# Gated expert feed-forward residual followed by masked additive-attention pooling over tokens

A Trainium2 kernel in raw Bass, and a series of changes to it. Each change is traced through the code, then its result is given.

For each weight tile and batch, PE forms the gate and up projections with a seven-product scheme on 2 x 2 blocks, each product run in three passes over `hi` and `lo` float32r parts. ACT and Pool round the `hi` parts, ACT applies Silu, DVE and Pool compute the `lo` remainders, and the down projection accumulates in the four PSUM banks `acc[d][t]` until `add_acc` adds them into `xT`. Weights arrive by DMA into the two slots of `raw` and `raw_d` and are split into rings of six tiles. The second layer scores `xT` with a tanh attention and pools it. Each engine has its own queue, and only counting semaphores such as `gu_split`, `gu_hi_done`, `xT_copied` and `p_done` order one engine against another.

## The inputs

The reference program's inputs, by name, type and shape:

~~~text
x: float32 [2, 1024, 256]
fside_Bx8_0: float32 [2, 8]
condB_sharedgateprob: float32 [2]
itok_B_0_2: int32 [2]
L0_cond_Wg: float32 [8, 256, 1024]
L0_cond_Wu: float32 [8, 256, 1024]
L0_cond_Wd: float32 [8, 1024, 256]
L0_cond_Sg: float32 [256, 1024]
L0_cond_Su: float32 [256, 1024]
L0_cond_Sd: float32 [1024, 256]
L1_cond_W1: float32 [256, 64]
L1_cond_b1: float32 [64]
L1_cond_v: float32 [64]
~~~

## The kernel

This version passes the check below. Parts that the changes do not touch are left out, as marked.

~~~python
from contextlib import ExitStack
from math import prod
import concourse.bass as bass
from concourse import mybir
F32 = mybir.dt.float32
F32R = mybir.dt.float32r
I32 = mybir.dt.int32
ALU = mybir.AluOpType
ACT = mybir.ActivationFunctionType
AX_X = mybir.AxisListType.X
P = 128
BANK = 512
NEG_INF = -1e30
XQ = {1: 0, 2: 1, 7: 2, 6: 3, 4: 4, 5: 5, 3: 6}
WQ = {1: 0, 2: 1, 3: 2, 5: 3, 7: 4, 6: 5, 4: 6}
NP = 7
def cond_resid_kernel(nc, x, fside, shared_gate, prompt_type, Wg, Wu, Wd, Sg, Su, Sd, W1, b1, v, out):
    B, S, D = x.shape
    E, _, F = Wg.shape
    A = W1.shape[1]
    KD = D // P
    NT = S // BANK
    NJ = S // P
    NEXP = E + 1
    FT = F // P
    CHUNK = 4
    FIRST = 8
    LAST = 12
    PAIR = 2
    LAG = 2
    HB = LAG + 1
    RING = 6
    RAWS = 2
    JB = BANK // D
    NB = NJ // JB
    PIECE = 2
    XA = D + 2
    LANES = (0, 32, 64)
    LANE = 32
    tiles = [(e, f) for e in range(NEXP) for f in range(FT)]
    uses, groups, turn_of = [], [], {}
    def turn(b, numbers):
        for k, n in enumerate(numbers):
            turn_of.setdefault(n, k)
            groups.append((b, n, k == 0, k == len(numbers) - 1))
    while tiles:
        size = FIRST if not uses else LAST if len(tiles) == LAST else CHUNK
        now, tiles = tiles[:size], tiles[size:]
        n0 = len(uses)
        uses += now + now[:-RING]
        turn(0, range(n0, n0 + size))
        turn(1, range(max(n0, n0 + size - RING), len(uses)))
    NU, NG = len(uses), len(groups)
    final_group = [max(i for i, g in enumerate(groups) if g[1] == n) for n in range(NU)]
    first_group = [min(i for i, g in enumerate(groups) if g[1] == n) for n in range(NU)]
    first_of_b = [min(i for i, g in enumerate(groups) if g[0] == b) for b in range(B)]
    round_at = {}
    for n in range(3, NU):
        at = n - 3
        if n >= RING:
            at = max(first_group[n] - 7 + min(turn_of[n], CHUNK - 1), max(round_at) + 1, final_group[n - RING])
        assert at <= first_group[n] - 2 and at not in round_at
        round_at[at] = n
    end_of_b = [max(i for i, g in enumerate(groups) if g[0] == b) for b in range(B)]
    acc_before = [sum(g[3] for g in groups[:i]) for i in range(NG)]
    acc_of_b = [acc_before[end_of_b[b]] + 1 for b in range(B)]
    x_dram = x.rearrange("b (h j p) d -> b h p j d", p=P, j=PIECE)
    out_dram = out.rearrange("b (h j p) d -> b h p j d", p=P, j=PIECE)
    with ExitStack() as ctx:
        base = (nc.sbuf_base + 511) // 512 * 512
        cursor = [base]
        def place(name, shape, dt, offset):
            return nc.alloc_sbuf_tensor_at(name, shape, dt, offset=offset)
        def sb(name, shape, dt=F32):
            offset = cursor[0]
            cursor[0] += (prod(shape[1:]) * 4 + 31) // 32 * 32
            return place(name, shape, dt, offset)
        def bank(name):
            return ctx.enter_context(nc.psum_tensor(name, [P, BANK], F32))
        def sem(name):
            return ctx.enter_context(nc.semaphore(name))
        xT = sb("xT", [P, B, KD, S])
        l1_at = []
        xs_hi, xs_lo = [], []
        for b in range(B):
            l1_at.append(cursor[0])
            xs_hi.append(sb(f"xs_hi{b}", [P, NP, BANK], F32R))
            xs_lo.append(sb(f"xs_lo{b}", [P, NP, BANK], F32R))
            cursor[0] = l1_at[b] + 5 * S * 4 + (NJ * XA * 4 + 511) // 512 * 512 + S * 4
        s_tmp = [place(f"s_tmp{n}", [P, BANK], F32, l1_at[n // 2] + (2 * NP + n % 2) * BANK * 4) for n in range(4)]
        raw = sb("raw", [P, RAWS, 8, PAIR * P])
        raw_d = sb("raw_d", [P, RAWS, PAIR, D])
        wd_hi = sb("wd_hi", [P, RING, D], F32R)
        wd_lo = sb("wd_lo", [P, RING, D], F32R)
        wq_hi = sb("wq_hi", [P, RING // 2, NP, P], F32R)
# ... lines 96 to 261 left out
        def dve_steps(b, *names):
            for name in names:
                DVE_L1[name, b] = len(DVE_L1) + 1
        HEAD = 2
        BLOCKS = ("blkmax", "diag", "before", "after")
        JOINS = ("bias", "max1", "max2")
        CARRIED = ("carg", "earg", "cmax")
        EDIAG = tuple(f"ediag{at}" for at in LANES)
        MAXIMA = ("neg", "negr", "negl", "neg0", "neg1")
# ... lines 271 to 276 left out
        COL = e_ps[:, 0:NJ]
        ROW = [ps[:, 0:P] for ps in (g_ps, acc[0][NT - 1])]
        BLK = [ps[:, 0:NJ] for ps in (e_ps, acc[1][NT - 1])]
        MAXB = [[e_ps, e_ps], [acc[d][NT - 1] for d in range(KD)]]
        SUM = [ps[:, 0:XA] for ps in (v_ps[0], g_ps)]
        POOLED = [v_ps[1], *(acc[d][0] for d in range(KD)), v_ps[0]]
        def weights(n):
            hi, lo = (wq_hi, wq_lo) if n % RING < RING // 2 else (wq_hi2, wq_lo2)
            return hi[:, n % RING % (RING // 2)], lo[:, n % RING % (RING // 2)]
        CONST_STEPS = 2 * NT + 2 + 4 + 2 + 1 + 3 + 1 + 1 + 1 + 1 + 6 + 3 + 3 + B * (2 + 4 + 6 + 3)
        SQ = {5: 0, 7: 1, 6: 2, 3: 3}
        BLOCK = {1: (0, 0), 2: (0, 1), 4: (1, 1)}
        ROUNDED = ((1, 2, 4, 7, 6, 5, 3), (1, 2, 7, 6, 4, 5, 3))
        COPIED = (1, 4, 2)
        def sum_of(b, q):
            if b == 0:
                return {7: acc[0][1], 5: v_ps[1], 6: acc[0][0], 3: acc[1][0]}[q][:]
            return s_tmp[SQ[q]][:]
        def x_source(b, q):
            if q in SQ:
                return sum_of(b, q)
            t, k = BLOCK[q]
            return xT[:, b, k, t * BANK:(t + 1) * BANK] if b else acc[k][t][:]
        def h_of(t, i):
            return h1[:] if t else v_ps[i % 2][:]
        block = ctx.enter_context(nc.Block())
        def load_w(queue, m, w, tiles, rows, sem):
            e, f = uses[m * PAIR]
            n = len(tiles)
            s, at, cols = m % RAWS, tiles[0] * P, slice((f + tiles[0]) * P, (f + tiles[0] + n) * P)
            queue.dma_start(raw[:, s, rows, at:at + n * P],
                            w[e % E][:, cols].rearrange("(k p) f -> p k f", p=P)).then_inc(sem, 16)
        def load_gu(queue, m):
            g, u = (Wg, Wu) if uses[m * PAIR][0] < E else ([Sg], [Su])
            load_w(queue, m, g, range(PAIR), slice(1, 3), staged_g[m % RAWS])
            load_w(queue, m, u, range(PAIR), slice(0, 4, 3), staged_u[m % RAWS])
        def load_d(queue, m):
            e, f = uses[m * PAIR]
            d = Wd[e] if e < E else Sd
            queue.dma_start(raw_d[:, m % RAWS, :, :],
                            d[f * P:(f + PAIR) * P, :].rearrange("(j p) d -> p j d", p=P)).then_inc(staged_d[m % RAWS], 16)
        def load_x(queue, b, i):
            queue.dma_start(x_nat[:, b, i * PIECE:(i + 1) * PIECE, :], x_dram[b, i]).then_inc(x_loaded[b][i], 16)
        @block.sync
        def _(sp):
# ... lines 322 to 340 left out
            for m in range(RAWS, NU // PAIR):
                sp.wait_ge(gu_split, (m - RAWS + 1) * PAIR)
                load_gu(sp, m)
                sp.wait_ge(d_split, (m - RAWS + 1) * PAIR)
                load_d(sp, m)
            for b in range(B):
# ... lines 347 to 351 left out
        def _(pool):
            steps = [0]
            t_steps = [0]
            def const(ins):
                steps[0] += 1
                ins.then_inc(const_step, 1)
                pool.wait_ge(const_step, steps[0])
            def t_made(ins):
                t_steps[0] += 1
                ins.then_inc(t_step, 1)
                pool.wait_ge(t_step, t_steps[0])
            nc.gpsimd.memset(zero[:], 0.0).then_inc(ones_ready, 1)
            nc.gpsimd.memset(ones[:], 1.0).then_inc(ones_ready, 1)
            pool.wait_ge(ones_ready, 2)
            nc.gpsimd.affine_select(out=ident[:], in_=ones[:], compare_op=ALU.is_equal, fill=0.0, base=0,
                                    pattern=[[1, P]], channel_multiplier=-1).then_inc(ident_ready, 1)
            def split(src, hi, lo, n, hi_done, hi_count, lo_done):
                nc.gpsimd.tensor_tensor(hi, src, zero[:, 0:1].unsqueeze(2).broadcast_to([P, n, P]),
                                        ALU.add).then_inc(hi_done, 1)
                pool.wait_ge(hi_done, hi_count)
                nc.gpsimd.tensor_tensor(lo, src, hi.bitcast(F32), ALU.subtract).then_inc(lo_done, 1)
            def combine(s, cols):
                w = raw[:, s, :, cols]
# ... lines 375 to 379 left out
            def split_d(n):
                s, j = n // PAIR % RAWS, n % PAIR
                if j == 0:
                    pool.wait_ge(staged_d[s], (n // PAIR // RAWS + 1) * 16)
                if n >= RING:
                    pool.wait_ge(down_done[1], final_group[n - RING] + 1)
                nc.gpsimd.tensor_tensor(wd_hi[:, n % RING, :], raw_d[:, s, j, :], zero[:, 0:1].broadcast_to([P, D]),
                                        ALU.add).then_inc(d_hi_done, 1)
                pool.wait_ge(d_hi_done, n + 1)
                nc.gpsimd.tensor_tensor(wd_lo[:, n % RING, :], raw_d[:, s, j, :], wd_hi[:, n % RING, :].bitcast(F32),
                                        ALU.subtract).then_inc(d_split, 1)
            def combine_pair(m):
                s = m % RAWS
                if m:
                    pool.wait_ge(staged_g[s], (m // RAWS + 1) * 16)
                    pool.wait_ge(staged_u[s], (m // RAWS + 1) * 16)
                    combine(s, slice(0, PAIR * P))
                    return
                hi, lo = weights(0)
                w = raw[:, s, :, 0:P]
                pool.wait_ge(first_g, 16)
                split(w[:, 1:3, :], hi[:, 0:2, :], lo[:, 0:2, :], 2, gu0_hi_done, 1, gu0_split)
                pool.wait_ge(first_u, 16)
                combine(s, slice(0, P))
                split(w[:, 3:8, :], hi[:, 2:NP, :], lo[:, 2:NP, :], NP - 2, gu_hi_done, 1, gu_split)
                pool.wait_ge(staged_g[s], 16)
                pool.wait_ge(staged_u[s], 16)
                combine(s, slice(P, PAIR * P))
            def constants():
# ... lines 409 to 429 left out
            def flags():
                pool.wait_ge(l1_loaded, (2 + 2 * NT) * 16)
                const(nc.gpsimd.tensor_copy(ptype[:], ptype_i[:]))
                const(nc.gpsimd.tensor_scalar(is_pre[:], ptype[:], 0.0, None, ALU.is_equal))
# ... lines 434 to 437 left out
                for flag, w in ((f_before, w_before), (f_after, w_after), (f_self, w_self)):
                    const(nc.gpsimd.tensor_scalar(flag[:], w[:], 1.0, -NEG_INF, ALU.subtract, ALU.mult))
                const(nc.gpsimd.tensor_tensor(cnt_slope[:], w_before[:], w_after[:], ALU.subtract))
                const(nc.gpsimd.tensor_scalar(cnt_rest[:], w_after[:], float(S - 1), None, ALU.mult))
                const(nc.gpsimd.tensor_tensor(cnt_rest[:], cnt_rest[:], w_self[:], ALU.add))
            def masks(b):
# ... lines 444 to 454 left out
                for m in (mask[:, b, :], blk_mask[:, b, :], blk_mask_to[:, b, :]):
                    const(nc.gpsimd.tensor_scalar(m, m, 1.0, -NEG_INF, ALU.subtract, ALU.mult))
            def make_gates():
                pool.wait_ge(gates_loaded, 2 * 16)
                nc.gpsimd.tensor_scalar(sg_rest[:], sg[:], -1.0, 1.0, ALU.mult, ALU.add).then_inc(gate_step, 1)
                nc.gpsimd.tensor_copy(gates[:, :, E:NEXP], sg[:].unsqueeze(2)).then_inc(gate_step, 1)
                pool.wait_ge(gate_step, 2)
                nc.gpsimd.tensor_tensor(gates[:, :, 0:E], probs[:], sg_rest[:].unsqueeze(2).broadcast_to([P, B, E]),
                                        ALU.mult).then_inc(gate_step, 1)
            EXTRA = {13: constants, 17: flags, 21: lambda: masks(0), 25: lambda: masks(1)}
            combine_pair(0)
            for n in range(NU):
                if n in EXTRA:
                    EXTRA[n]()
                if n % PAIR == 0 and n + PAIR < NU:
                    combine_pair(n // PAIR + 1)
                if n == 0:
                    make_gates()
                split_d(n)
            assert steps[0] == CONST_STEPS
            for b in range(B):
                pool.wait_ge(p_done[3], end_of_b[b] + 1)
                nc.gpsimd.memset(x1[b][:, :, D:XA], 1.0).then_inc(x1_ones, 1)
                nc.gpsimd.memset(e_diag[b][:], 0.0).then_inc(diag_zeroed, 1)
        @block.scalar
        def _(act):
            load_x(act, 0, 1)
            load_w(act, 0, Wg, (0,), slice(1, 3), first_g)
            load_w(act, 0, Wu, (0,), slice(0, 4, 3), first_u)
            act.wait_ge(ones_ready, 2)
            nc.scalar.activation(warm[:], zero[:], ACT.Silu).then_inc(warm_done, 1)
            def copy_xT(b, *blocks):
                for t, k in blocks:
                    act.wait_ge(xT_done, (b * NT + t) * KD + k + 1)
                    nc.scalar.activation(xT[:, b, k, t * BANK:(t + 1) * BANK], acc[k][t][:],
                                         ACT.Copy).then_inc(xT_copied, 1)
            def round_x(b, q):
                if q in SQ:
                    act.wait_ge(s_done[b], SQ[q] + 1)
                elif b == 0:
                    act.wait_ge(xT_done, BLOCK[q][0] * KD + BLOCK[q][1] + 1)
                nc.scalar.activation(xs_hi[b][:, XQ[q], :], x_source(b, q), ACT.Copy).then_inc(xs_hi_done[b], 1)
            def round_w(n):
                act.wait_ge(t_step, 3 * (n // PAIR + 2 if n >= PAIR else n + 1))
                if n >= RING:
                    act.wait_ge(p_done[3], final_group[n - RING] + 1)
                elif n >= RING // 2:
                    act.wait_ge(xT_done, B * KD * NT)
                s, j = n // PAIR % RAWS, n % PAIR
                part = slice(2 if n == 1 else 0, NP)
                nc.scalar.activation(weights(n)[0][:, part, :], raw[:, s, 1 + part.start:8, j * P:(j + 1) * P],
                                     ACT.Copy).then_inc(gu_hi_done, 1)
            def seed(i):
                act.wait_ge(p_done[1], i + 1)
# ... lines 509 to 513 left out
            def gate_first(i):
                act.wait_ge(p_done[2], i + 1)
                if i >= 2:
                    act.wait_ge(h_done[0], i - 1)
                nc.scalar.activation(silu0[:, i % 2, :], g_ps[:], ACT.Silu).then_inc(silu0_done, 1)
            def keep_p7(i):
                act.wait_ge(p_done[7], i + 1)
                if i:
                    act.wait_ge(up1_done, i)
                nc.scalar.activation(p7_sb[:], e_ps[:], ACT.Copy).then_inc(p7_copied, 1)
            def keep_v(i):
                act.wait_ge(p_done[6], i + 1)
                if i:
                    act.wait_ge(gate1_done, i)
                nc.scalar.activation(v_part[:], v_ps[i % 2][:], ACT.Copy).then_inc(v_copied, 1)
            def gate_second(i):
                act.wait_ge(gate1_done, i + 1)
                if i:
                    act.wait_ge(h_done[1], i)
                nc.scalar.activation(silu1[:], gate1[:], ACT.Silu).then_inc(silu1_done, 1)
            def round_h(t, i):
                act.wait_ge(h_done[t], i + 1)
                if i >= HB:
                    act.wait_ge(down_done[t], i - HB + 1)
                nc.scalar.activation(h_hi[t][:, i % HB, :], h_of(t, i), ACT.Copy).then_inc(h_hi_done[t], 1)
            def tanh(b):
                act.wait_ge(attn_done, b + 1)
                nc.scalar.activation(attnT[b][:], e_ps[:], ACT.Tanh, bias=b1_sb[:, 0:1]).then_inc(tanh_done, 1)
            def copy_col(b):
                act.wait_ge(col_done, b + 1)
                n = len(LANES)
                nc.scalar.activation(score_col[:, b, 0:n * LANE].rearrange("p (n j) -> p n j", j=LANE)[:, :, 0:NJ],
                                     COL.unsqueeze(1).broadcast_to([P, n, NJ]), ACT.Copy).then_inc(col_ready, 1)
            def copy_row(b):
                act.wait_ge(row_done, b + 1)
                nc.scalar.activation(row[b][:], ROW[b], ACT.Copy).then_inc(row_copied, 1)
                nc.scalar.activation(row_self[b][:], ROW[b], ACT.Identity,
                                     bias=f_self[:, b:b + 1]).then_inc(row_copied, 1)
            def copy_max(n):
                act.wait_ge(max_done, n + 1)
                nc.scalar.activation(carry[0][:, n * BANK:(n + 1) * BANK], MAXB[0][n][:],
                                     ACT.Copy).then_inc(max_copied, 1)
            def copy_x1(b, *banks):
                for n in banks:
                    act.wait_ge(x1_done, b * NB + n + 1)
                    nc.scalar.activation(x1[b][:, n * JB:(n + 1) * JB, 0:D],
                                         X1[b][n][:].rearrange("p (j d) -> p j d", d=D),
                                         ACT.Copy).then_inc(x1_copied, 1)
            def exp_blocks(b):
                act.wait_ge(dve_l1, DVE_L1["earg", b])
                nc.scalar.activation(e_blk[:, b, :], e_blk[:, b, :], ACT.Exp).then_inc(e_done, 1)
            def copy_sum(b):
                act.wait_ge(sum_done, b + 1)
                nc.scalar.activation(blk_sum[:, b, :], SUM[b], ACT.Copy).then_inc(sum_rounded, 1)
# ... lines 568 to 579 left out
            def round_carry(b, n):
                half = slice(n * BANK, (n + 1) * BANK)
                act.wait_ge(carry_exp, b * NJ + (n + 1) * BANK // P)
                act.wait_ge(max_done, (b + 1) * NT)
                nc.scalar.activation(carry_r[b][:, half], carry[b][:, half], ACT.Copy).then_inc(carry_rounded, 1)
            def exp_probs(b, blocks):
                act.wait_ge(col_ready, b + 1)
                for j in blocks:
                    act.wait_ge(dve_l1, DVE_L1[f"parg{j * P // BANK}", b])
                    nc.scalar.activation(probT[b][:, j, :], probT[b][:, j, :], ACT.Exp,
                                         bias=score_col[:, b, j:j + 1]).then_inc(prob_done, 1)
            def first_bank(k):
                if k == 0:
                    tanh(0)
                elif k == 1:
                    copy_col(0)
                elif k == 2:
                    copy_x1(0, 0)
                elif k == 4:
                    copy_x1(0, 3)
                elif k in (5, 6):
                    copy_max(k - 5)
            def second_bank(k):
                if k == 1:
                    copy_row(0)
                elif k in (2, 3):
                    copy_x1(0, k - 1)
            round_x(0, 1)
            round_x(0, 2)
            act.wait_ge(xs_split[0], 1)
            copy_xT(0, BLOCK[1])
            copy_xT(0, BLOCK[4])
            act.wait_ge(xs_split[0], 2)
            copy_xT(0, BLOCK[2])
            seed(0)
            round_x(0, 4)
            round_x(0, 7)
            act.wait_ge(staged_g[0], 16)
            nc.scalar.activation(weights(1)[0][:, 0:2, :], raw[:, 0, 1:3, P:PAIR * P], ACT.Copy).then_inc(gu1_hi_done, 1)
            gate_first(0)
            round_x(0, 6)
            act.wait_ge(s_done[0], SQ[6] + 1)
            round_x(0, 5)
            keep_p7(0)
            round_x(0, 3)
            keep_v(0)
            round_w(1)
            ROUND_X1 = {3: (1, 2), 4: (7, 6), 5: (4, 5), 6: (3,)}
            for i in range(NG):
                if i + 1 < NG:
                    seed(i + 1)
                gate_second(i)
                first_bank(i - L1_AT)
                if i == 0:
                    round_w(2)
                if i + 1 < NG:
                    gate_first(i + 1)
                round_h(1, i)
                if i + 1 < NG:
                    keep_p7(i + 1)
                round_h(0, i)
                if i + 1 < NG:
                    keep_v(i + 1)
                second_bank(i - L1_AT)
                if i < NT:
                    copy_xT(1, (i, 0), (i, 1))
                if i in round_at:
                    round_w(round_at[i])
                for q in ROUND_X1.get(i, ()):
                    round_x(1, q)
            exp_blocks(0)
            exp_carry(0, range(NJ))
            for n in range(NT):
                round_carry(0, n)
            exp_probs(0, range(NJ))
            tanh(1)
            copy_col(1)
            copy_row(1)
            copy_sum(0)
            copy_x1(1, 0, 1)
            exp_blocks(1)
            copy_x1(1, 2, 3)
# ... lines 662 to 669 left out
        def _(dve):
            nc.vector.memset(blank[:].bitcast(F32), 0.0).then_inc(blank_ready, 1)
            def half_of(b, t, k):
                return xT[:, b, k, t * BANK:(t + 1) * BANK]
            def combine_x(b, q):
                a11, a12, a21, a22 = (half_of(b, t, k) for t in range(NT) for k in range(KD))
                if b:
                    dve.wait_ge(xs_split[0], NP)
                dst = sum_of(b, q)
                if q == 5:
                    ins = nc.vector.scalar_tensor_tensor(out=dst, in0=a21 if b else acc[0][1][:], scalar=-1.0, in1=a22,
                                                         op0=ALU.mult, op1=ALU.subtract)
                elif q == 7:
                    ins = nc.vector.tensor_tensor(dst, a11, a21 if b else acc[0][1][:], ALU.subtract)
                elif q == 6:
                    dve.wait_ge(s_done[b], SQ[5] + 1)
                    ins = nc.vector.scalar_tensor_tensor(out=dst, in0=sum_of(b, 5), scalar=-1.0, in1=a11,
                                                         op0=ALU.mult, op1=ALU.subtract)
                else:
                    dve.wait_ge(s_done[b], SQ[6] + 1)
                    ins = nc.vector.tensor_tensor(dst, a12, sum_of(b, 6), ALU.subtract)
                ins.then_inc(s_done[b], 1)
            def rest_x(b, q):
                dve.wait_ge(xs_hi_done[b], ROUNDED[b].index(q) + 1)
                if b == 0 and q == 4:
                    dve.wait_ge(xT_copied, COPIED.index(q) + 1)
                nc.vector.tensor_tensor(xs_lo[b][:, XQ[q], :], x_source(b, q),
                                        xs_hi[b][:, XQ[q], :].bitcast(F32), ALU.subtract).then_inc(xs_split[b], 1)
            def rest_w(n):
                dve.wait_ge(gu_hi_done, n + 1)
                hi, lo = weights(n)
                s, j = n // PAIR % RAWS, n % PAIR
                part = slice(2 if n == 1 else 0, NP)
                nc.vector.tensor_tensor(lo[:, part, :], raw[:, s, 1 + part.start:8, j * P:(j + 1) * P],
                                        hi[:, part, :].bitcast(F32), ALU.subtract).then_inc(gu_split, 1)
            rest_x(0, 1)
            rest_x(0, 2)
            dve.wait_ge(xT_done, KD + 1)
            nc.vector.tensor_copy(half_of(0, 1, 0), acc[0][1][:]).then_inc(xT_own, 1)
            dve.wait_ge(xT_copied, COPIED.index(4) + 1)
            combine_x(0, 5)
            dve.wait_ge(xT_own, 1)
            combine_x(0, 7)
            combine_x(0, 6)
            rest_x(0, 7)
            dve.wait_ge(xs_hi_done[0], ROUNDED[0].index(6) + 1)
            dve.wait_ge(xT_copied, COPIED.index(2) + 1)
            combine_x(0, 3)
            for q in (6, 4):
                rest_x(0, q)
            dve.wait_ge(gu1_hi_done, 1)
            nc.vector.tensor_tensor(weights(1)[1][:, 0:2, :], raw[:, 0, 1:3, P:PAIR * P],
                                    weights(1)[0][:, 0:2, :].bitcast(F32), ALU.subtract).then_inc(gu1_split, 1)
            rest_x(0, 5)
            rest_w(1)
            rest_x(0, 3)
            COMBINE_X1 = {2: (5, 7), 3: (6,), 4: (3,)}
            REST_X1 = {4: (1,), 5: (2, 7), 6: (6, 4), 7: (5, 3)}
            dve.wait_ge(gate_step, 3)
            def gate_of(i):
                b, n = groups[i][:2]
                e = uses[n][0]
                return gates[:, b, e:e + 1]
            def second_gate(i):
                dve.wait_ge(p_done[4], i + 1)
                dve.wait_ge(v_copied, i + 1)
                if i:
                    dve.wait_ge(silu1_done, i)
                nc.vector.tensor_tensor(gate1[:], e_ps[:], v_part[:], ALU.add).then_inc(gate1_done, 1)
            def second_up(i):
                dve.wait_ge(p_done[5], i + 1)
                dve.wait_ge(p7_copied, i + 1)
                nc.vector.tensor_tensor(up1[:], v_ps[i % 2][:], p7_sb[:], ALU.add).then_inc(up1_done, 1)
            def hidden_second(i):
                dve.wait_ge(silu1_done, i + 1)
                dve.wait_ge(up1_done, i + 1)
                if i:
                    dve.wait_ge(h_split[1], i)
                nc.vector.scalar_tensor_tensor(out=h1[:], in0=silu1[:], scalar=gate_of(i), in1=up1[:],
                                               op0=ALU.mult, op1=ALU.mult).then_inc(h_done[1], 1)
            def hidden_first(i):
                dve.wait_ge(silu0_done, i + 1)
                dve.wait_ge(p_done[3], i + 1)
                nc.vector.scalar_tensor_tensor(out=v_ps[i % 2][:], in0=silu0[:, i % 2, :], scalar=gate_of(i),
                                               in1=v_ps[i % 2][:], op0=ALU.mult, op1=ALU.mult).then_inc(h_done[0], 1)
            def rest_h(t, i):
                dve.wait_ge(h_hi_done[t], i + 1)
                nc.vector.tensor_tensor(h_lo[t][:, i % HB, :], h_of(t, i), h_hi[t][:, i % HB, :].bitcast(F32),
                                        ALU.subtract).then_inc(h_split[t], 1)
            def add_acc(t, i):
                b = groups[i][0]
                half = slice(t * BANK, (t + 1) * BANK)
                dve.wait_ge(down_done[t], i + 1)
                for d in range(KD):
                    nc.vector.tensor_tensor(xT[:, b, d, half], acc[d][t][:], xT[:, b, d, half],
                                            ALU.add).then_inc(acc_read[t], 1)
            counted = [0]
            def step_done(name, b, ins):
                counted[0] += 1
                assert DVE_L1[name, b] == counted[0], (name, b)
                ins.then_inc(dve_l1, 1)
            def after_step(name, b):
                dve.wait_ge(dve_l1, DVE_L1[name, b])
# ... lines 773 to 823 left out
            def prob_args(b, n):
                dve.wait_ge(max_done, b * NT + n + 1)
                if b == 0:
                    dve.wait_ge(max_copied, n + 1)
                k = BANK // P
                step_done(f"parg{n}", b, nc.vector.tensor_tensor(
                    probT[b][:, n * k:(n + 1) * k, :], MAXB[b][n][:].rearrange("p (j q) -> p j q", q=P),
                    mask[:, b, :].unsqueeze(1).broadcast_to([P, k, P]), ALU.add))
# ... lines 832 to 838 left out
            def rest_carry(b, n):
                half, rows = slice(n * BANK, (n + 1) * BANK), slice(LANES[2], LANES[2] + LANE)
                dve.wait_ge(carry_rounded, b * NT + n + 1)
                nc.vector.tensor_tensor(carry_r[b][rows, half], carry[b][rows, half],
                                        carry_r[b][rows, half].bitcast(F32), ALU.subtract).then_inc(carry_done, 1)
            def rest_sum(b):
                rows = slice(LANES[1], LANES[1] + LANE)
                dve.wait_ge(sum_rounded, b + 1)
                nc.vector.tensor_tensor(blk_sum[rows, b, :], SUM[b][rows, :], blk_sum[rows, b, :].bitcast(F32),
                                        ALU.subtract).then_inc(sum_copied, 1)
            def finish(b, blocks):
                for j in blocks:
                    ps = POOLED[j % len(POOLED)]
                    dve.wait_ge(pool_done, b * NJ + j + 1)
                    step_done(f"den{j}", b, nc.vector.tensor_tensor(den[:, b, j:j + 1], ps[:, D:D + 1],
# ... lines 854 to 860 left out
            def second_layer(k):
                if k == 1:
                    dve.wait_ge(const_step, CONST_STEPS)
                    block_maxima(0)
                elif k == 2:
                    max_joins(0)
                elif k == 3:
                    negative_maxima(0)
                elif k == 4:
                    for n in range(NT):
                        spread_out(0, n)
            def second_layer_bank(k):
                if k == 3:
                    carried_maxima(0)
                elif k in (5, 6):
                    prob_args(0, k - 5)
            for i in range(NG):
                second_gate(i)
                if i >= NT and i - 1 in round_at:
                    rest_w(round_at[i - 1])
                second_up(i)
                if i > LAG and groups[i - LAG - 1][3]:
                    add_acc(1, i - LAG - 1)
                hidden_second(i)
                second_layer_bank(i - L1_AT)
                if i >= LAG and groups[i - LAG][3]:
                    add_acc(0, i - LAG)
                hidden_first(i)
                if i < NT:
                    rest_w(i + 2)
                rest_h(1, i)
                rest_h(0, i)
                second_layer(i - L1_AT)
                if i == 2:
                    dve.wait_ge(xT_copied, len(BLOCK) + KD * NT)
                for q in COMBINE_X1.get(i, ()):
                    combine_x(1, q)
                for q in REST_X1.get(i, ()):
                    rest_x(1, q)
            block_weights(0)
            add_acc(0, NG - 1)
            add_acc(1, NG - 1)
            for n in range(NT):
                rest_carry(0, n)
            block_maxima(1)
# ... lines 906 to 912 left out
            for n in range(NT):
                prob_args(1, n)
            half = len(POOLED)
            finish(0, range(half))
            rest_carry(1, 0)
# ... lines 918 to 923 left out
        def _(pe):
            def transpose_x(b, *halves):
                n = NJ // NT
                for t in halves:
                    for k in range(KD):
                        for j in range(n):
                            if k == 0 and j % PIECE == 0:
                                pe.wait_ge(x_loaded[b][(t * n + j) // PIECE], 16)
                            mm = nc.tensor.transpose(acc[k][t][:, j * P:(j + 1) * P],
                                                     x_nat[:, b, t * n + j, k * P:(k + 1) * P], ident[:])
                        mm.then_inc(xT_done, 1)
            def keep_busy(n, *banks):
                for k in range(n):
                    nc.tensor.matmul(banks[k % len(banks)][:], blank[:, 0:P], blank[:], start=True, stop=True)
            def three_pass(ps, w_hi, w_lo, a_hi, a_lo, start, stop):
                nc.tensor.matmul(ps, w_hi, a_hi, start=start, stop=False, skip_group_check=True)
                nc.tensor.matmul(ps, w_lo, a_hi, start=False, stop=False, skip_group_check=True)
                return nc.tensor.matmul(ps, w_hi, a_lo, start=False, stop=stop, skip_group_check=True)
# ... lines 942 to 948 left out
            def gate_start(i):
# ... lines 950 to 954 left out
                elif i == first_group[n]:
                    pe.wait_ge(gu_split, n + 1)
                if i:
                    pe.wait_ge(silu0_done, i)
                if i - 2 in bank_users and bank_users[i - 2][1]:
                    pe.wait_ge(*bank_users[i - 2][1])
                product(1, i, g_ps, True)
            def gate_end(i):
                pe.wait_ge(seeded, i + 1)
                product(2, i, g_ps, False)
            def p7(i):
                if i < 2:
                    pe.wait_ge(gu_split, i + 1)
                if i:
                    pe.wait_ge(gate1_done, i)
                if i - 1 in bank_users:
                    pe.wait_ge(*bank_users[i - 1][0])
                product(7, i, e_ps, True)
            def p6(i):
                product(6, i, v_ps[i % 2], False)
            def p4(i):
                pe.wait_ge(p7_copied, i + 1)
                product(4, i, e_ps, False)
            def p5(i):
                pe.wait_ge(v_copied, i + 1)
                product(5, i, v_ps[i % 2], False)
            def p3(i):
                pe.wait_ge(up1_done, i + 1)
                product(3, i, v_ps[i % 2], False)
            def down(t, i):
                b, n, first, end = groups[i]
                if i == first_group[n]:
                    pe.wait_ge(d_split, n + 1)
                if first and acc_before[i]:
                    pe.wait_ge(acc_read[t], KD * acc_before[i])
                elif first:
                    pe.wait_ge(xT_copied, len(BLOCK) + KD * NT)
                pe.wait_ge(h_split[t], i + 1)
                for d in range(KD):
                    cols = slice(d * P, (d + 1) * P)
                    mm = three_pass(acc[d][t][:], wd_hi[:, n % RING, cols], wd_lo[:, n % RING, cols],
                                    h_hi[t][:, i % HB, :], h_lo[t][:, i % HB, :], first, end)
                mm.then_inc(down_done[t], 1)
            def attn(b):
                for t in range(NT):
                    pe.wait_ge(acc_read[t], KD * acc_of_b[b])
                    for k in range(KD):
                        mm = nc.tensor.matmul(e_ps[:], W1_sb[:, k, (1 - t) * A:(1 - t) * A + P],
                                              xT[:, b, k, t * BANK:(t + 1) * BANK], start=t == 0 and k == 0,
                                              stop=t == NT - 1 and k == KD - 1, skip_group_check=True)
                mm.then_inc(attn_done, 1)
            def score_cols(b):
                pe.wait_ge(tanh_done, b + 1)
                n = NJ // NT
                for j in range(n):
                    mm = nc.tensor.matmul(COL[:, j::n], attnT[b][:, j * P:(j + 1) * P], v_sb[:], start=True, stop=True)
                mm.then_inc(col_done, 1)
            def score_rows(b):
                pe.wait_ge(col_ready, b + 1)
                nc.tensor.transpose(ROW[b], score_col[:, b, :], ident[:]).then_inc(row_done, 1)
            def spread_blocks(b):
                pe.wait_ge(dve_l1, DVE_L1["diag", b])
                nc.tensor.matmul(BLK[b], ones[0:NJ, :], blk_max_diag[:, b, :], start=True,
                                 stop=True).then_inc(blk_done, 1)
            def spread_maxima(b, n):
                pe.wait_ge(dve_l1, DVE_L1[f"neg{n}", b])
                nc.tensor.matmul(MAXB[b][n][:], ones[0:2 * LANE, :].bitcast(F32R),
                                 neg_max[b][:, n * BANK // P:(n + 1) * BANK // P, :],
                                 start=True, stop=True).then_inc(max_done, 1)
            def transpose_x1(b, *banks):
                for n in banks:
                    if n >= 2:
                        pe.wait_ge(x1_copied, b * NB + n - 1)
# ... lines 1028 to 1042 left out
            def pooled(b, blocks):
                for j in blocks:
                    n = b * NJ + j
                    if n >= len(POOLED):
                        pe.wait_ge(out_done, n - len(POOLED) + 1)
                    elif j == len(POOLED) - 1:
                        pe.wait_ge(sum_copied, 1)
# ... lines 1050 to 1064 left out
            def first_bank(k):
                if k in range(7):
                    pe.wait_ge(gate1_done, L1_AT + k + 1)
                if k == 0:
                    attn(0)
                elif k == 1:
                    score_cols(0)
                elif k == 2:
                    transpose_x1(0, 0)
                elif k == 3:
                    spread_blocks(0)
                elif k == 4:
                    transpose_x1(0, 3)
                elif k in (5, 6):
                    spread_maxima(0, k - 5)
            def second_bank(k):
                if k in range(1, 4):
                    pe.wait_ge(silu0_done, L1_AT + k + 2)
                if k == 1:
                    score_rows(0)
                elif k in (2, 3):
                    transpose_x1(0, k - 1)
            pe.wait_ge(blank_ready, 1)
# ... lines 1088 to 1096 left out
            keep_busy(4, e_ps)
            p7(0)
            p6(0)
            for i in range(NG):
                if i == L1_AT:
                    pe.wait_ge(const_step, CONST_STEPS)
                p4(i)
                if i + 1 < NG:
                    gate_start(i + 1)
                p5(i)
                first_bank(i - L1_AT)
                if i >= LAG:
                    down(0, i - LAG)
                if i + 1 < NG:
                    gate_end(i + 1)
                p3(i)
                if i == 0:
                    pe.wait_ge(xs_split[0], NP)
                    pe.wait_ge(xT_own, 1)
                    transpose_x(1, *range(NT))
                if i + 1 < NG:
                    p7(i + 1)
                    p6(i + 1)
                second_bank(i - L1_AT)
                if i >= LAG:
                    down(1, i - LAG)
            for t in range(NT):
                down(t, NG - LAG)
            for t in range(NT):
                down(t, NG - 1)
            attn(1)
            pe.wait_ge(h_split[0], NG)
            block_sums(0, range(2))
            score_cols(1)
            block_sums(0, range(2, 3))
            score_rows(1)
# ... lines 1133 to 1140 left out
            transpose_x1(1, 2, 3)
            for j in range(0, len(POOLED), HEAD):
                pooled(0, range(j, j + HEAD))
            block_sums(1, range(NJ))
            for j in range(len(POOLED), NJ, HEAD):
                pooled(0, range(j, j + HEAD))
            for j in range(0, NJ, HEAD):
                pooled(1, range(j, j + HEAD))
_INS = ["x", "fside_Bx8_0", "condB_sharedgateprob", "itok_B_0_2", "L0_cond_Wg", "L0_cond_Wu", "L0_cond_Wd",
        "L0_cond_Sg", "L0_cond_Su", "L0_cond_Sd", "L1_cond_W1", "L1_cond_b1", "L1_cond_v"]
def kernel(**inputs):
# ... lines 1152 to 1156 left out
    for name in _INS:
        a = np.ascontiguousarray(inputs[name])
        arrays[f"in_{name}"] = a
        args.append(nc.dram_tensor(f"in_{name}", a.shape, mybir.dt.from_np(a.dtype), kind="ExternalInput").ap())
    args.append(nc.dram_tensor("out_x", inputs["x"].shape, F32, kind="ExternalOutput").ap())
# ... lines 1162 to 1164 left out
~~~

## The check

Each version is built for the chip and then run in the instruction-level simulator with its race detector on. The run must end, and the outputs must be finite and agree with the reference within bounds. A version can fail by a data race (a PSUM bank conflict among them), a semaphore race, a deadlock, NaN or inf, wrong values, a read of memory that it has not written, or a refusal by the build. The simulator fills memory that was never written with NaN and refuses most reads of bytes that still belong to an earlier tile.

## Change 1, to the kernel above

~~~diff
--- before.py
+++ after.py
@@ -471,6 +471,11 @@
                 if n == 0:
                     make_gates()
                 split_d(n)
+                if n == 0:
+                    hi, lo = weights(PAIR)
+                    pool.wait_ge(gu_hi_done, PAIR + 1)
+                    pool.wait_ge(gu_split, PAIR)
+                    nc.gpsimd.tensor_tensor(lo[:], raw[:, 1, 1:8, 0:P], hi[:].bitcast(F32), ALU.subtract).then_inc(gu_split, 1)
             assert steps[0] == CONST_STEPS
             for b in range(B):
                 pool.wait_ge(p_done[3], end_of_b[b] + 1)
@@ -632,18 +637,26 @@
                 first_bank(i - L1_AT)
                 if i == 0:
                     round_w(2)
+                elif i == 2:
+                    copy_xT(1, (1, 1))
                 if i + 1 < NG:
                     gate_first(i + 1)
+                if i == 0:
+                    copy_xT(1, (0, 0))
+                elif i == 1:
+                    round_w(3)
                 round_h(1, i)
+                if i == 0:
+                    copy_xT(1, (0, 1))
                 if i + 1 < NG:
                     keep_p7(i + 1)
                 round_h(0, i)
                 if i + 1 < NG:
                     keep_v(i + 1)
                 second_bank(i - L1_AT)
-                if i < NT:
-                    copy_xT(1, (i, 0), (i, 1))
-                if i in round_at:
+                if i == 1:
+                    copy_xT(1, (1, 0))
+                if i in round_at and i:
                     round_w(round_at[i])
                 for q in ROUND_X1.get(i, ()):
                     round_x(1, q)
@@ -697,6 +710,8 @@
                                         xs_hi[b][:, XQ[q], :].bitcast(F32), ALU.subtract).then_inc(xs_split[b], 1)
             def rest_w(n):
                 dve.wait_ge(gu_hi_done, n + 1)
+                if n == PAIR + 1:
+                    dve.wait_ge(gu_split, n)
                 hi, lo = weights(n)
                 s, j = n // PAIR % RAWS, n % PAIR
                 part = slice(2 if n == 1 else 0, NP)
@@ -721,11 +736,8 @@
             nc.vector.tensor_tensor(weights(1)[1][:, 0:2, :], raw[:, 0, 1:3, P:PAIR * P],
                                     weights(1)[0][:, 0:2, :].bitcast(F32), ALU.subtract).then_inc(gu1_split, 1)
             rest_x(0, 5)
-            rest_w(1)
-            rest_x(0, 3)
             COMBINE_X1 = {2: (5, 7), 3: (6,), 4: (3,)}
             REST_X1 = {4: (1,), 5: (2, 7), 6: (6, 4), 7: (5, 3)}
-            dve.wait_ge(gate_step, 3)
             def gate_of(i):
                 b, n = groups[i][:2]
                 e = uses[n][0]
@@ -745,6 +757,8 @@
                 dve.wait_ge(up1_done, i + 1)
                 if i:
                     dve.wait_ge(h_split[1], i)
+                else:
+                    dve.wait_ge(gate_step, 3)
                 nc.vector.scalar_tensor_tensor(out=h1[:], in0=silu1[:], scalar=gate_of(i), in1=up1[:],
                                                op0=ALU.mult, op1=ALU.mult).then_inc(h_done[1], 1)
             def hidden_first(i):
@@ -876,9 +890,13 @@
                     prob_args(0, k - 5)
             for i in range(NG):
                 second_gate(i)
-                if i >= NT and i - 1 in round_at:
+                if i == 0:
+                    rest_x(0, 3)
+                elif i >= NT and i - 1 in round_at:
                     rest_w(round_at[i - 1])
                 second_up(i)
+                if i == 0:
+                    rest_w(1)
                 if i > LAG and groups[i - LAG - 1][3]:
                     add_acc(1, i - LAG - 1)
                 hidden_second(i)
@@ -886,8 +904,8 @@
                 if i >= LAG and groups[i - LAG][3]:
                     add_acc(0, i - LAG)
                 hidden_first(i)
-                if i < NT:
-                    rest_w(i + 2)
+                if i == 1:
+                    rest_w(3)
                 rest_h(1, i)
                 rest_h(0, i)
                 second_layer(i - L1_AT)
@@ -1109,11 +1127,11 @@
                     down(0, i - LAG)
                 if i + 1 < NG:
                     gate_end(i + 1)
-                p3(i)
                 if i == 0:
                     pe.wait_ge(xs_split[0], NP)
                     pe.wait_ge(xT_own, 1)
                     transpose_x(1, *range(NT))
+                p3(i)
                 if i + 1 < NG:
                     p7(i + 1)
                     p6(i + 1)
~~~

The change moves the `lo` subtraction of tile 2 from DVE to Pool, spreads batch 1's `copy_xT` calls, `round_w(3)` and the early rests over the first iterations, and issues `transpose_x(1, ...)` ahead of `p3(0)`. Two things are to be checked: whether each count of `gu_split`, raised by Pool and DVE, stands for tiles finished in order, and whether the reordered queues' waits form no cycle.

Pool raises `gu_split` to 1 in `combine_pair(0)`. DVE's `rest_w(1)` follows `second_gate(0)`, which waits for `p4(0)`; PE issues that after `p7(0)`, whose wait is `gu_split` at 1, so `rest_w(1)` makes 2. Pool's subtraction waits on `pool.wait_ge(gu_split, PAIR)` and makes 3. `rest_w(3)` waits on `dve.wait_ge(gu_split, n)` with n = 3 and makes 4; all later adds are DVE's. Each count c stands for tiles 0 to c - 1.

`rest_x(0, 3)` needs `round_x(0, 3)`, ahead of ACT's loop, and follows `second_gate(0)`, so `xs_split[0]` reaches 7 and the transposes pass before `p3(0)`. `rest_w(1)` needs `p5(0)`, issued before the transposes. Pool has passed `make_gates` and `split_d(0)` when it waits, and `round_w(2)` needs nothing behind that wait. In iteration 2, `down(0, 0)` waits for `xT_copied` at 3 + 4 = 7; ACT issues `copy_xT(1, (1, 1))` before `gate_first(3)`, which waits for `gate_end(3)` behind `down(0, 0)`. These waits form no cycle.

Verdict: it passes the check.

Result: the version passed the check.

## Change 2, on top of change 1

~~~diff
--- before.py
+++ after.py
@@ -904,8 +904,8 @@
                 if i >= LAG and groups[i - LAG][3]:
                     add_acc(0, i - LAG)
                 hidden_first(i)
-                if i == 1:
-                    rest_w(3)
+                if i < NT:
+                    rest_w(i + 2)
                 rest_h(1, i)
                 rest_h(0, i)
                 second_layer(i - L1_AT)
~~~

The change lets DVE call `rest_w(i + 2)` in both of the first two iterations, where it called only `rest_w(3)` in the second. Two things are to be checked: whether the `lo` half of `weights(2)` has a single writer or ordered writers across Pool and DVE, and whether every `gu_split` threshold waited on still stands for the tiles it names.

Pool's subtraction after `split_d(0)` writes `lo[:]` of `weights(PAIR)`, which is tile 2. In iteration 0 DVE now runs `rest_w(2)`, where `part` is `slice(0, NP)`, so it writes the same bytes. Its only wait is `gu_hi_done` at 3, raised by ACT; the `gu_split` wait is taken for n = 3 alone. The latest Pool step that DVE has behind it is the third `gate_step` of `make_gates`, awaited in `hidden_second(0)`. `split_d(0)` and the tile 2 subtraction come after that on Pool. Pool's waits, `gu_hi_done` at 3 and `gu_split` at 2, are met before `rest_w(2)` too. Neither write is ordered against the other.

Tile 2 now adds to `gu_split` twice, so Pool, `rest_w(1)` and the two subtractions make 4 with tile 3 unsplit. For m = 3, SP's wait for 4 then lets `load_gu` refill the `raw` slot tile 3 still needs. That second fault is met later, since the extra count exists only after both writes. The first is a data race on `lo` of tile 2.

Verdict: it fails with a data race.

Result: the version failed with a data race.

~~~text
RaceCondition: Single-core race (core 0)
WRITE(wq_lo_63) without proper synchronization with prior op WRITE(wq_lo_63) which is Pool instruction #27, but this WRITE is only synchronized with Pool instructions through #24.
Prior Instruction I-439 :  PL TensorTensor wait:S[gu_split]>=2 out=[dt.float32r@wq_lo_63_set+1792:[[2688, 128], [1, 896]]] in=[dt.float32@raw_58_set+2304:[[4096, 128], [256, 7], [1, 128]], dt.float32@wq_hi_62_set+1792:[[2688, 128], [1, 896]]] op=AluOpType.subtract  update:S[gu_split]++1
Current Instruction I-4695 : DVE TensorTensor wait:S[gu_hi_done]>=3 out=[dt.float32r@wq_lo_63_set+1792:[[2688, 128], [1, 896]]] in=[dt.float32@raw_58_set+2304:[[4096, 128], [256, 7], [1, 128]], dt.float32@wq_hi_62_set+1792:[[2688, 128], [1, 896]]] op=AluOpType.subtract  update:S[gu_split]++1
~~~

## Change 3, to the kernel above

~~~diff
--- before.py
+++ after.py
@@ -988,7 +988,7 @@
                 if first and acc_before[i]:
                     pe.wait_ge(acc_read[t], KD * acc_before[i])
                 elif first:
-                    pe.wait_ge(xT_copied, len(BLOCK) + KD * NT)
+                    pe.wait_ge(xT_copied, len(BLOCK) + KD * (t + 1))
                 pe.wait_ge(h_split[t], i + 1)
                 for d in range(KD):
                     cols = slice(d * P, (d + 1) * P)
~~~

The change lowers the `xT_copied` count that `down(t, i)` awaits before the first accumulation, from all of batch 1's blocks to `KD * (t + 1)` of them. Two things are to be checked: whether the copies counted by that value include every read of `acc[d][t]` for that `t`, and whether DVE's reads of batch 1's `xT` keep a wait covering all blocks.

`copy_xT` reads `acc[k][t][:]` and adds one to `xT_copied`. ACT makes three copies for batch 0, then (0, 0), (0, 1), (1, 0), (1, 1) for batch 1. The Trainium skill's PSUM page states that ScalarE's queue is strict FIFO, so counts 4 to 7 name those copies in order. With `len(BLOCK)` = 3 and `KD` = 2, `down(0, 0)` waits for 5, which covers `acc[0][0]` and `acc[1][0]`; `down(1, 0)` waits for 7, which adds `acc[0][1]` and `acc[1][1]`. Batch 1's other sources are `xT` and `s_tmp`, and batch 0's were closed by `pe.wait_ge(xs_split[0], NP)` and `xT_own` before the transposes. Each bank is free when its accumulation starts.

DVE first reads batch 1's `xT` in `combine_x(1, 5)`, in iteration 2. Ahead of it stands `dve.wait_ge(xT_copied, len(BLOCK) + KD * NT)`, still 7. `rest_x(1, 1)` follows in iteration 4, and the first `add_acc` comes after the eight-tile opening turn. All these reads sit behind that wait.

Verdict: it passes the check.

Result: the version passed the check.

## Change 4, on top of change 3

~~~diff
--- before.py
+++ after.py
@@ -641,9 +641,9 @@
                 if i + 1 < NG:
                     keep_v(i + 1)
                 second_bank(i - L1_AT)
-                if i < NT:
-                    copy_xT(1, (i, 0), (i, 1))
-                if i in round_at:
+                if i == 1:
+                    copy_xT(1, (1, 0))
+                if i in round_at and i:
                     round_w(round_at[i])
                 for q in ROUND_X1.get(i, ()):
                     round_x(1, q)
@@ -886,8 +886,8 @@
                 if i >= LAG and groups[i - LAG][3]:
                     add_acc(0, i - LAG)
                 hidden_first(i)
-                if i < NT:
-                    rest_w(i + 2)
+                if i == 1:
+                    rest_w(3)
                 rest_h(1, i)
                 rest_h(0, i)
                 second_layer(i - L1_AT)
@@ -1109,11 +1109,11 @@
                     down(0, i - LAG)
                 if i + 1 < NG:
                     gate_end(i + 1)
-                p3(i)
                 if i == 0:
                     pe.wait_ge(xs_split[0], NP)
                     pe.wait_ge(xT_own, 1)
                     transpose_x(1, *range(NT))
+                p3(i)
                 if i + 1 < NG:
                     p7(i + 1)
                     p6(i + 1)
~~~

The change edits which batch 1 `copy_xT`, `round_w` and `rest_w` calls run in the first iterations, and issues `transpose_x(1, ...)` ahead of `p3(0)`. Two things are to be checked: whether the remaining `copy_xT` calls fill all of batch 1's `xT` and bring `xT_copied` to each count awaited, and whether tiles 2 and 3 still get their `hi` and `lo` parts and their `gu_split` counts.

For batch 1 the only `copy_xT` call left is `copy_xT(1, (1, 0))`. With batch 0's three copies, `xT_copied` ends at 4, while `down(0, 0)` awaits 3 + 2 = 5 and DVE awaits 7 in iteration 2. Neither can be met, and three blocks of batch 1's `xT` stay unwritten. Both waits belong to iteration 2.

In iteration 1 `gu_split` stands at 2: Pool's split of tile 0 and `rest_w(1)`. `rest_w(2)` is no longer called, so tile 2 gets no `lo` part, and `round_w(3)` is gone as well. PE issues `p4(1)` and then `gate_start(2)`, where `pe.wait_ge(gu_split, n + 1)` asks for 3. The next add is `rest_w(3)`, near the end of DVE's iteration 1. Before it stands `second_up(1)`, which waits for `p_done[5]` at 2. That count comes from `p5(1)`, queued behind `gate_start(2)` on PE. PE waits for DVE and DVE for PE, before either reaches the `xT_copied` waits: a deadlock.

Verdict: it deadlocks.

Result: the version deadlocked.

~~~text
DeadlockException: Deadlock detected!
simulate(): machine quiescent with 5 timeline(s) still parked — deadlock:
  Core 0: PE waits for DVE, DVE waits for PE.
  Core 0: PE is stuck at I-7927 (EventSemaphore, just before kernel.py:939): gu_split (Sem140) is 2 and must be >= 3. DVE I-4701 (TensorTensor, kernel.py:703) would add 1, but comes 6 instructions after I-4691, where DVE is stuck; 76 more instructions would add to it.
  Core 0: DVE is stuck at I-4691 (EventSemaphore, just before kernel.py:742): p5_done (Sem147) is 1 and must be >= 2. PE I-7934 (Matmult, kernel.py:941) would add 1, but comes 6 instructions after I-7927, where PE is stuck; 142 more instructions would add to it.
[cut]
~~~

## Change 5, on top of change 1

~~~diff
--- before.py
+++ after.py
@@ -474,7 +474,6 @@
                 if n == 0:
                     hi, lo = weights(PAIR)
                     pool.wait_ge(gu_hi_done, PAIR + 1)
-                    pool.wait_ge(gu_split, PAIR)
                     nc.gpsimd.tensor_tensor(lo[:], raw[:, 1, 1:8, 0:P], hi[:].bitcast(F32), ALU.subtract).then_inc(gu_split, 1)
             assert steps[0] == CONST_STEPS
             for b in range(B):
@@ -1006,7 +1005,7 @@
                 if first and acc_before[i]:
                     pe.wait_ge(acc_read[t], KD * acc_before[i])
                 elif first:
-                    pe.wait_ge(xT_copied, len(BLOCK) + KD * NT)
+                    pe.wait_ge(xT_copied, len(BLOCK) + KD * (t + 1))
                 pe.wait_ge(h_split[t], i + 1)
                 for d in range(KD):
                     cols = slice(d * P, (d + 1) * P)
~~~

The change drops Pool's wait on `gu_split` before its subtraction for tile 2 and lowers the `xT_copied` count that the first `down(t, i)` awaits. Two things are to be checked: whether the copies counted by `KD * (t + 1)` include every read of `acc[d][t]`, and whether `gu_split` can reach `PAIR` only after `rest_w(1)` has finished with `raw` and `weights(1)`.

ACT copies batch 0's three blocks, then (0, 0), (0, 1), (1, 0) and (1, 1) of batch 1, so `xT_copied` runs from 4 to 7 in that order. `down(0, 0)` waits for 3 + 2 = 5, past the reads of `acc[0][0]` and `acc[1][0]`; `down(1, 0)` waits for 7, past those of `acc[0][1]` and `acc[1][1]`. This place holds.

`gu_split` is 1 after Pool's split of tile 0. Two adds may follow: DVE's `rest_w(1)`, after `second_up(0)`, and Pool's subtraction for tile 2. Pool now waits only on `gu_hi_done` at 3, which counts `hi` roundings: Pool's first, `round_w(1)`, `round_w(2)`. None of them follows `rest_w(1)`. Pool can therefore bring the count to 2 itself. For m = 2, SP's `sp.wait_ge(gu_split, (m - RAWS + 1) * PAIR)` asks for 2 and passes after either add. If Pool's comes first, `load_gu` rewrites row 3 of `raw` slot 0 while `rest_w(1)` still reads rows 3 to 7, and `p7(1)` may read an unfinished `lo`. The threshold has two meanings: a semaphore race.

Verdict: it fails with a semaphore race.

Result: the version failed with a semaphore race.

~~~text
SemaphoreRace: SP (I-186) waits for semaphore $140 gu_split >= 2, which can be met by Pool (I-411) (incremented it to 1), DVE (I-4685) (incremented it to 2) and also by Pool (I-411) (incremented it to 1), Pool (I-438) (incremented it to 3): on hardware the wait may pass after either.
~~~

## Change 6, on top of change 1

~~~diff
--- before.py
+++ after.py
@@ -736,8 +736,11 @@
             nc.vector.tensor_tensor(weights(1)[1][:, 0:2, :], raw[:, 0, 1:3, P:PAIR * P],
                                     weights(1)[0][:, 0:2, :].bitcast(F32), ALU.subtract).then_inc(gu1_split, 1)
             rest_x(0, 5)
+            rest_w(1)
+            rest_x(0, 3)
             COMBINE_X1 = {2: (5, 7), 3: (6,), 4: (3,)}
             REST_X1 = {4: (1,), 5: (2, 7), 6: (6, 4), 7: (5, 3)}
+            dve.wait_ge(gate_step, 3)
             def gate_of(i):
                 b, n = groups[i][:2]
                 e = uses[n][0]
@@ -757,8 +760,6 @@
                 dve.wait_ge(up1_done, i + 1)
                 if i:
                     dve.wait_ge(h_split[1], i)
-                else:
-                    dve.wait_ge(gate_step, 3)
                 nc.vector.scalar_tensor_tensor(out=h1[:], in0=silu1[:], scalar=gate_of(i), in1=up1[:],
                                                op0=ALU.mult, op1=ALU.mult).then_inc(h_done[1], 1)
             def hidden_first(i):
@@ -890,13 +891,9 @@
                     prob_args(0, k - 5)
             for i in range(NG):
                 second_gate(i)
-                if i == 0:
-                    rest_x(0, 3)
-                elif i >= NT and i - 1 in round_at:
+                if i >= NT and i - 1 in round_at:
                     rest_w(round_at[i - 1])
                 second_up(i)
-                if i == 0:
-                    rest_w(1)
                 if i > LAG and groups[i - LAG - 1][3]:
                     add_acc(1, i - LAG - 1)
                 hidden_second(i)
@@ -1006,7 +1003,7 @@
                 if first and acc_before[i]:
                     pe.wait_ge(acc_read[t], KD * acc_before[i])
                 elif first:
-                    pe.wait_ge(xT_copied, len(BLOCK) + KD * NT)
+                    pe.wait_ge(xT_copied, len(BLOCK) + KD * (t + 1))
                 pe.wait_ge(h_split[t], i + 1)
                 for d in range(KD):
                     cols = slice(d * P, (d + 1) * P)
~~~

The change returns `rest_w(1)`, `rest_x(0, 3)` and the `gate_step` wait to before DVE's main loop, and lowers the `xT_copied` count that the first `down(t, i)` awaits. Two things are to be checked: whether DVE's earlier waits can be met without any step that follows them on DVE, and whether the copies counted by `KD * (t + 1)` include every read of `acc[d][t]`.

`rest_w(1)` waits for `gu_hi_done` at 2, raised by ACT's `round_w(1)` after `keep_p7(0)`, `round_x(0, 3)` and `keep_v(0)`. Those need `p7(0)` and `p6(0)`, which PE issues before its loop, and `s_done[0]` at 4, from `combine_x(0, 3)` earlier on DVE. `p7(0)` itself waits for `gu_split` at 1, so `rest_w(1)` makes exactly 2. `rest_x(0, 3)` waits for the seventh `xs_hi_done[0]`, which `round_x(0, 3)` raises ahead of `round_w(1)` on ACT, and lifts `xs_split[0]` to 7 for the transposes. `gate_step` reaches 3 in `make_gates`, which Pool runs before its wait on `gu_split` at `PAIR`. None of these needs a DVE step of the main loop.

`copy_xT` for batch 1 runs as (0, 0), (0, 1) in iteration 0, (1, 0) in iteration 1 and (1, 1) in iteration 2. After batch 0's three copies those are counts 4 to 7. `down(0, 0)` awaits 5, past both reads of `acc[d][0]`; `down(1, 0)` awaits 7, past both reads of `acc[d][1]`. Batch 1's remaining sources are `xT` and `s_tmp`, so no read of a bank is missed.

Verdict: it passes the check.

Result: the version passed the check.
